# A change to a kernel

A Trainium2 kernel in raw Bass for eight cores. Each change is traced through the code before it is run; then its result is given, and at the end why.

## The inputs

From the reference program:

~~~python
kernel_name = 'mk_adaln_d1_jaxref_1024_7e81a6'
def setup_inputs(seed: int = 0):
    np.random.seed(seed)
    _w = jnp.asarray
    def _L0_attn_setup():
        import jax, jax.numpy as jnp
        import numpy as np
        K_HEADS = 16
        key = jax.random.key(seed)
        k1, k2 = jax.random.split(key)
        z = jax.random.normal(k1, (2, 2048, 1024), dtype=jnp.float32)
        W_qkv = jax.random.normal(k2, (3072, 1024), dtype=jnp.float32) * (1.0 / np.sqrt(1024))
        return {'z': z, 'W_qkv': W_qkv}
    _L0_attn_in = _L0_attn_setup()
    def _L0_ffn_setup():
        import jax, jax.numpy as jnp
        import numpy as np
        HIDDEN = 1024
        INNER = 4096
        def _weight_quant(w):
            scale = 1.0 / jnp.clip(jnp.mean(jnp.abs(w)), 1e-05)
            wq = jnp.clip(jnp.round(w * scale), -1.0, 1.0) / scale
            return w + jax.lax.stop_gradient(wq - w)
        def _act_quant(x):
            scale = 127.0 / jnp.clip(jnp.max(jnp.abs(x), axis=-1, keepdims=True), 1e-05)
            xq = jnp.clip(jnp.round(x * scale), -128.0, 127.0) / scale
            return x + jax.lax.stop_gradient(xq - x)
        def _bitlinear(x, w):
            return jnp.einsum('bsi,oi->bso', _act_quant(x), _weight_quant(w))
        key = jax.random.key(seed)
        k0, k1, k2, k3 = jax.random.split(key, 4)
        x = jax.random.normal(k0, (4, 2048, HIDDEN), dtype=jnp.float32)
        w_gate = jax.random.normal(k1, (INNER, HIDDEN), dtype=jnp.float32) / np.sqrt(HIDDEN)
        w_up = jax.random.normal(k2, (INNER, HIDDEN), dtype=jnp.float32) / np.sqrt(HIDDEN)
        w_down = jax.random.normal(k3, (HIDDEN, INNER), dtype=jnp.float32) / np.sqrt(INNER)
        return {'x': x, 'w_gate': w_gate, 'w_up': w_up, 'w_down': w_down}
    _L0_ffn_in = _L0_ffn_setup()
    _L0_c = _w((lambda *s: np.random.randn(*s).astype(np.float32) * 0.05)(8, 1024))
    _L0_wmod = _w((lambda *s: np.random.randn(*s).astype(np.float32) * 0.05)(1024, 6 * 1024) * (1024 ** -0.5))
    _d = {
        "L0_attn_z": _L0_attn_in["z"],
        "L0_attn_W_qkv": _L0_attn_in["W_qkv"],
        "L0_ffn_w_gate": _L0_ffn_in["w_gate"],
        "L0_ffn_w_up": _L0_ffn_in["w_up"],
        "L0_ffn_w_down": _L0_ffn_in["w_down"],
        "L0_c": _L0_c,
        "L0_wmod": _L0_wmod,
    }
    _x0 = _d["L0_attn_z"]
    _d["L0_attn_z"] = jax.random.normal(jax.random.fold_in(jax.random.key(seed), 1), (8, 2048, 1024), dtype=_x0.dtype)
    del _x0
    return _d
~~~

## The kernel

This version passes the check below. Parts that the changes do not touch are left out, as marked.

~~~python
import numpy as np
import concourse.bass as bass
import concourse.mybir as mybir
from collections import deque
from concourse.bass_utils import run_bass_kernel_spmd
F32 = mybir.dt.float32
BF16 = mybir.dt.bfloat16
I32 = mybir.dt.int32
FP8 = mybir.dt.float8e4
AF = mybir.ActivationFunctionType
ALU = mybir.AluOpType
AX = mybir.AxisListType.X
D, T, NH, DH, NI = 1024, 2048, 16, 64, 4096
NP = NH // 2
NDB = D // 128
RND = 1.5 * 2.0 ** 23
EPS = 1e-5
ROOT = float(127 << 22)
TOP = 320.0
NPT = 8
class Lane:
    def __init__(self, nc, eng, name):
        self.e = eng
        self.sem = nc.alloc_semaphore("done_" + name)
        self.n = 0
        self.seen = {}
    def did(self, ins):
        ins.then_inc(self.sem, 1)
        self.n += 1
        return (self.sem, self.n)
    def need(self, *toks):
        for tok in toks:
            if tok is None:
                continue
            sem, val = tok
            if self.seen.get(id(sem), 0) < val:
                self.e.wait_ge(sem, val)
                self.seen[id(sem)] = val
class Flow:
    def __init__(self, nc, name):
        self.sem = nc.alloc_semaphore("dma_" + name)
        self.n = 0
    def go(self, lane, out, in_, **kw):
        lane.e.dma_start(out=out, in_=in_, **kw).then_inc(self.sem, 16)
        self.n += 16
        return (self.sem, self.n)
    def tok(self):
        return (self.sem, self.n) if self.n else None
def build_nc():
    nc = bass.Bass("TRN2", target_bir_lowering=False)
    PE, V = Lane(nc, nc.tensor, "pe"), Lane(nc, nc.vector, "dve")
    S, G = Lane(nc, nc.scalar, "act"), Lane(nc, nc.gpsimd, "pool")
    Y = Lane(nc, nc.sync, "sp")
    def din(name, shape, dt=F32):
        return nc.dram_tensor(name, shape, dt, kind="ExternalInput").ap()
    x_d = din("x", [T, D])
    xT_d = din("xT", [D, T])
    c_d = din("c", [1, D])
    wmod_d = din("wmodT", [6 * D, D])
    wqk_d = din("wqk", [NP * 128, 2048])
    wv_d = din("wv", [4 * 128, 2048])
    wg_d = din("wg", [128, 32768])
    wu_d = din("wu", [128, 32768])
    wd_d = din("wd", [128, 32768])
    identf_d = din("identf", [128, 128])
    onesf_d = din("onesf", [128, 128])
    onesb_d = din("onesb", [128, 128], BF16)
    bswap_d = din("bswap", [128, 128], BF16)
    cst_d = din("cst", [128, 4])
    x2_d = nc.dram_tensor("x2d", [4 * NP * 128, 512], F32, kind="Internal").ap()
    td_d = nc.dram_tensor("td", [128, 32768], FP8, kind="Internal").ap()
    out_d = nc.dram_tensor("outT", [D, T], F32, kind="ExternalOutput").ap()
    base = -(-nc.sbuf_base // 32) * 32
    KB = 1024
    def at(name, kb, shape, dt):
        return nc.alloc_sbuf_tensor_at(name, shape, dt, offset=base + int(kb * KB))[:]
# ... lines 77 to 112 left out
    PT = [at("PT%d" % i, o + 2 * i, [128, 1024], BF16) for i in range(NPT)]
# ... lines 114 to 116 left out
    o = 173
    stg = [at("stg%d" % i, o + 4 * i, [128, 1024], F32) for i in range(4)]
    o = 189
    Rt = at("Rt", o, [128, 512], F32)
    Dt = at("Dt", o + 2, [128, 1024], F32)
    xr = [at("xr%d" % i, o + 6 + 2 * i, [128, 512], F32) for i in range(2)]
    sqn = [at("sqn%d" % i, o + 10 + i, [128, 512], BF16) for i in range(2)]
    yrt = at("yrt", o + 12, [128, 512], F32)
    tdo = [at("tdo%d" % i, o + 14 + i, [128, 1024], FP8) for i in range(2)]
    Dc = at("Dc", o + 16, [128, 32], F32)
# ... lines 127 to 152 left out
    psS = nc.alloc_psum_tensor("psS", [128, 2048], F32)[:]
    psV = nc.alloc_psum_tensor("psV", [128, 1024], F32)[:]
    psA, psD = psV[:, 0:512], psV[:, 512:1024]
    psP = nc.alloc_psum_tensor("psP", [128, 1024], F32)[:]
    def bankS(i):
        return psS[:, i * 512:(i + 1) * 512]
    def bankP(i):
        return psP[:, i * 512:(i + 1) * 512]
    blk = nc.Block()
    blk.__enter__()
    f_c = Flow(nc, "const")
    for dst, src in [(cst, cst_d), (ident, identf_d), (onesf, onesf_d), (onesb, onesb_d),
                     (bswap, bswap_d)]:
        f_c.go(Y, dst, src)
    t_const = f_c.go(Y, cB, bass.AP(c_d.tensor, 0, [[0, 128], [1, D]]))
    for lane in (V, S, PE, G):
        lane.need(t_const)
    t_silc = S.did(S.e.activation(cB, cB, AF.Silu))
    f_wm = [Flow(nc, "wm%d" % i) for i in range(6)]
    wm_free = [None] * 6
    wm_tok = {}
    modt = {}
    def mod_load(k):
        b = k % 6
        Y.need(wm_free[b])
        wm_tok[k] = f_wm[b].go(Y, wm[b], wmod_d[k * 128:(k + 1) * 128, :])
    mj = {"t": None}
    def mod_dot(k):
        b = k % 6
        V.need(wm_tok[k], t_silc, mj["t"])
        t = V.did(V.e.scalar_tensor_tensor(mjunk, wm[b], 1.0, cB, ALU.mult, ALU.mult,
                                           accum_out=modv[:, k:k + 1]))
        mj["t"] = wm_free[b] = modt[k] = t
    def gate_vec(dst, col):
        src = modv[:, col:col + 8]
        tq, uq = gtmp[:, 0:8], gtmp[:, 8:16]
        V.need(modt[col + 7], gate_vec_t[0])
        a = V.did(V.e.tensor_scalar(tq, src, 0.25, None, ALU.max))
        b = V.did(V.e.tensor_scalar(uq, src, -0.25, None, ALU.min))
        c_ = V.did(V.e.tensor_scalar(dst, src, 0.0, None, ALU.is_ge))
        V.need(b)
        d_ = V.did(V.e.tensor_sub(tq, tq, uq))
        V.need(d_)
        e_ = V.did(V.e.tensor_mul(dst, dst, tq))
        V.need(e_)
        gate_vec_t[0] = V.did(V.e.tensor_add(dst, dst, uq))
        return gate_vec_t[0]
    gate_vec_t = [None]
    p_free = [None, None]
    p_next = [0]
    p_one = [False]
    def take_bank(b=None):
        if b is None:
            b = 1 if p_one[0] else p_next[0] % 2
            p_next[0] += 1
        PE.need(p_free[b])
        return b
    jobs = deque()
    job_state = {"cur": None, "due": 0.0}
    def job(n, needs, mm, after, cost):
        jobs.append((n, needs, mm, after))
        job_state["due"] += cost
    def run_jobs(budget):
        used = 0.0
        while used < budget:
            if job_state["cur"] is None:
                if not jobs:
                    return used
                n, needs, mm, after = jobs.popleft()
                needs()
                job_state["cur"] = [n, 0, mm, after, take_bank()]
            cur = job_state["cur"]
            ins, cost = cur[2](cur[1], bankP(cur[4]))
            cur[1] += 1
            used += cost
            job_state["due"] -= cost
            if cur[1] == cur[0]:
                tok = PE.did(ins)
                p_free[cur[4]] = cur[3](bankP(cur[4]), tok)
                job_state["cur"] = None
        return used
    f_wqk = [Flow(nc, "wqk%d" % i) for i in range(2)]
    f_wv = Flow(nc, "wv")
    wqk_tok, wv_tok = {}, {}
    wqk_free, wv_free = [None, None], [None]
    def load_wqk(c):
        G.need(wqk_free[c % 2])
        wqk_tok[c] = f_wqk[c % 2].go(G, wqk[c % 2], wqk_d[c * 128:(c + 1) * 128, :])
    def load_wv(p):
        G.need(wv_free[0])
        wv_tok[p] = f_wv.go(G, wv, wv_d[p * 128:(p + 1) * 128, :])
    exp_tok, s_tok, av_tok = {}, {}, {}
    k_tok, q_tok, v_tok = {}, {}, {}
    sq_free = [None, None]
    sq_n = [0]
    km_tok = {}
    def half(hd):
        return slice(64 * hd, 64 * hd + 64)
    def job_qk(c, w, n):
        wt = wqk[c % 2]
        if w:
            dst = [Kz[c % 2][h][half(h), n * 512:(n + 1) * 512] for h in range(2)]
            reader = s_tok.get((c - 2) * 64 + 63)
        else:
            dst = [Qz[(4 * c + n) % 3][h][half(h), :] for h in range(2)]
            reader = s_tok.get((4 * c + n - 3) * 16 + 15)
        sb = sq_n[0] % 2
        sq_n[0] += 1
        st = {}
        def needs():
            PE.need(wqk_tok[c])
        def mm(i, bank):
            return PE.e.matmul(bank, wt[:, (w * 8 + i) * 128:(w * 8 + i + 1) * 128],
                               hA[:, i * T + n * 512:i * T + (n + 1) * 512],
                               start=(i == 0), stop=(i == 7)), 1.0
        def after(bank, tok):
            wqk_free[c % 2] = tok
            S.need(tok, sq_free[sb])
            st["sq"] = S.did(S.e.activation(sqn[sb], bank, AF.Square))
            V.need(st["sq"], reader, ones_tok)
            V.did(V.e.tensor_copy(dst[0], bank[half(0), :]))
            t = V.did(V.e.tensor_copy(dst[1], bank[half(1), :]))
            if w:
                k_tok[(c, n)] = t
            return t
        job(8, needs, mm, after, 8.0)
        def needs_n():
            PE.need(st["sq"])
        def mm_n(i, bank):
            return PE.e.matmul(bank, bswap, sqn[sb], start=True, stop=True), 1.0
        def after_n(bank, tok):
            sq_free[sb] = tok
            V.need(tok)
            if w:
                t = V.did(V.e.reduce_max(nkm[:, n:n + 1], bank, axis=AX))
                if n == 3:
                    V.need(t)
                    a = V.did(V.e.reduce_max(nkm[:, 4:5], nkm[:, 0:4], axis=AX))
                    V.need(a)
                    a = V.did(V.e.tensor_scalar(nkm[:, 5:6].bitcast(I32),
                                                nkm[:, 4:5].bitcast(I32), 0.5, ROOT,
                                                ALU.mult, ALU.add))
                    V.need(a)
                    km_tok[c] = V.did(V.e.tensor_scalar(nkm[:, 6 + c % 2:7 + c % 2], nkm[:, 5:6],
                                                        -1.0, None, ALU.mult))
                return t
            t = V.did(V.e.tensor_scalar(yrt.bitcast(I32), bank.bitcast(I32), 0.5, ROOT,
                                        ALU.mult, ALU.add))
            V.need(t, km_tok[c])
            col = nkm[:, 6 + c % 2:7 + c % 2]
            qz = Qz[(4 * c + n) % 3]
            V.did(V.e.tensor_scalar(qz[0][64:65, :], yrt[64:65, :], col[64:65, :], TOP,
                                    ALU.mult, ALU.add))
            q_tok[(c, n)] = V.did(V.e.tensor_scalar(qz[1][0:1, :], yrt[0:1, :], col[0:1, :], TOP,
                                                    ALU.mult, ALU.add))
            return t
        return lambda: job(1, needs_n, mm_n, after_n, 1.0)
    def job_v(p, u):
        def needs():
            PE.need(wv_tok[p])
        def mm(i, bank):
            k, db = i // 8, i % 8
            kt = 2 * u + k
            return PE.e.matmul(bank[:, k * 256:(k + 1) * 256],
                               hA[:, db * T + kt * 128:db * T + (kt + 1) * 128],
                               wv[:, db * 256:(db + 1) * 256],
                               start=(db == 0), stop=(db == 7)), 0.5
        def after(bank, tok):
            wv_free[0] = tok
            for j in range(2):
                c = 2 * p + j
                V.need(tok, av_tok.get((c - 3) * 64 + 63), ones_tok)
                dst = Vt[c % 3][:, u * 512:(u + 1) * 512].rearrange(
                    "p (k h e) -> p k h e", k=2, h=2)[:, :, :, 0:64]
                src = bank.rearrange("p (k j h e) -> p k j h e", k=2, j=2, h=2)[:, :, j, :, :]
                t = V.did(V.e.tensor_copy(dst, src))
                v_tok[(c, u)] = t
            return t
        job(16, needs, mm, after, 8.0)
    for i in range(3):
        G.did(G.e.memset(Vt[i], 1.0))
    for i in range(3):
        for h in range(2):
            G.did(G.e.memset(Qz[i][h], 0.0))
    for i in range(2):
        for h in range(2):
            ones_tok = G.did(G.e.memset(Kz[i][h], 0.0))
            G.need(ones_tok)
            row = 64 * (1 - h)
            ones_tok = G.did(G.e.memset(Kz[i][h][row:row + 1, :], 1.0))
            G.need(ones_tok)
    load_wqk(0)
    load_wv(0)
    load_wqk(1)
    f_x = [Flow(nc, "x%d" % i) for i in range(8)]
    x_tok, x_free = {}, [None] * 8
    def x_load(t):
        Y.need(x_free[t % 8])
        x_tok[t] = f_x[t % 8].go(Y, xin[t % 8], x_d[t * 128:(t + 1) * 128, :])
    for k in range(6):
        mod_load(k)
    for t in range(4):
        x_load(t)
    bankS_free = [None] * 4
    bns_t = [None]
    stat_t, norm_t = {}, {}
    def stats(n):
# ... lines 360 to 373 left out
        bns_t[0] = stat_t[n] = V.did(V.e.scalar_tensor_tensor(
            rstd[:, 8:12], mu4, -1.0, rstd[:, 4:8], ALU.mult, ALU.mult))
    def normalize(n):
        S.need(stat_t[n])
        for i in range(4):
            xs = xin[(n * 4 + i) % 8]
            norm_t[n] = S.did(S.e.activation(xs, xs, AF.Identity, scale=rstd[:, 4 + i:5 + i],
                                             bias=rstd[:, 8 + i:9 + i]))
    def turn(n):
        PE.need(norm_t[n])
        last = [None, None]
        for db in range(8):
            b = db % 4
# ... lines 387 to 392 left out
            dst = hA[:, db * T + n * 512:db * T + (n + 1) * 512]
            if db % 2 or db == 4:
                S.need(tp, t_avec)
                bankS_free[b] = last[0] = S.did(S.e.activation(
                    dst, bankS(b), AF.Identity, scale=avec[:, db:db + 1], bias=modv[:, db:db + 1]))
            else:
                V.need(tp, t_avec)
                bankS_free[b] = last[1] = V.did(V.e.tensor_scalar(
                    dst, bankS(b), avec[:, db:db + 1], modv[:, db:db + 1], ALU.mult, ALU.add))
        for i in range(4):
            x_free[(n * 4 + i) % 8] = tp
# ... lines 404 to 406 left out
        if n == 1:
            for k in range(16, 22):
                mod_load(k)
        PE.need(last[0], last[1])
    def project(n):
        norm_k = job_qk(0, 1, n)
        job_v(0, 2 * n)
        norm_k()
        norm_q = job_qk(0, 0, 0) if n == 3 else None
        job_v(0, 2 * n + 1)
        if norm_q:
            norm_q()
        run_jobs(1e9)
# ... lines 420 to 424 left out
    stats(0)
    normalize(0)
    for k in range(12, 16):
        mod_dot(k - 6)
        mod_load(k)
    for k in range(10, 16):
        mod_dot(k)
    V.need(modt[15])
    t_avec = V.did(V.e.tensor_scalar(avec, modv[:, 8:16], 1.0, None, ALU.add))
    turn(0)
    for n in range(4):
        if n < 3:
            stats(n + 1)
            normalize(n + 1)
        project(n)
        if n < 3:
            turn(n + 1)
    f_st = [Flow(nc, "stg%d" % i) for i in range(4)]
    st_free = [None] * 4
    st_n = [0]
    tern_tok = {}
    mean_tok = [None, None, None]
    p1_last = [None]
    f_td = [Flow(nc, "tdo%d" % i) for i in range(2)]
    bg = deque()
    def piece_mean(m, k):
        src = (wg_d, wu_d, wd_d)[m]
        st = {}
        def load():
            b = st["b"] = st_n[0] % 4
            st_n[0] += 1
            Y.need(st_free[b])
            st["t"] = f_st[b].go(Y, stg[b], src[:, k * 1024:(k + 1) * 1024])
        def red():
            b = st["b"]
            V.need(st["t"])
            st_free[b] = mean_tok[m] = V.did(V.e.reduce_sum(
                macc[:, m * 32 + k:m * 32 + k + 1], stg[b], axis=AX, apply_absolute_value=True))
        return load, [red]
    def piece_tern(m, k):
        src = (wg_d, wu_d, wd_d)[m]
        st = {}
        def load():
            b = st["b"] = st_n[0] % 4
            st_n[0] += 1
            Y.need(st_free[b])
            st["t"] = f_st[b].go(Y, stg[b], src[:, k * 1024:(k + 1) * 1024])
        def p1():
            b = st["b"]
            G.need(st["t"], scale_tok[m])
            t = G.did(G.e.tensor_scalar(stg[b], stg[b], mstat[:, 4 * m + 1:4 * m + 2], RND,
                                        ALU.mult, ALU.add))
            G.need(t)
            st["p1"] = G.did(G.e.tensor_scalar(stg[b], stg[b], RND + 1.0, RND - 1.0,
                                               ALU.min, ALU.max))
        def p2():
            b = st["b"]
            if m < 2:
                dst = (tg, tu)[m][:, k * 1024:(k + 1) * 1024]
            else:
                dst = tdo[k % 2]
                V.need(f_td[k % 2].tok())
            V.need(st["p1"])
            if m == 0:
                V.need(x_free[7])
            t = V.did(V.e.tensor_scalar(dst, stg[b], -RND, None, ALU.add, saturate=False))
            st_free[b] = tern_tok[(m, k)] = t
            if m == 2:
                Y.need(t)
                f_td[k % 2].go(Y, td_d[:, k * 1024:(k + 1) * 1024], tdo[k % 2])
        return load, [p1, p2]
    scale_tok = [None, None, None]
    def job_scale(m):
        ms = mstat[:, 4 * m:4 * m + 4]
        def needs():
            V.need(mean_tok[m])
            t = V.did(V.e.reduce_sum(ms[:, 2:3], macc[:, m * 32:(m + 1) * 32], axis=AX))
            PE.need(t)
        def mm(i, bank):
            return PE.e.matmul(bank[:, 0:1], onesf, ms[:, 2:3], start=True, stop=True), 0.5
        def after(bank, tok):
            V.need(tok)
            t = V.did(V.e.tensor_scalar(ms[:, 0:1], bank[:, 0:1], 1.0 / (NI * D), 1e-5,
                                        ALU.mult, ALU.max))
            V.need(t)
            scale_tok[m] = V.did(V.e.reciprocal(ms[:, 1:2], ms[:, 0:1]))
            return t
        jobs.appendleft((1, needs, mm, after))
        job_state["due"] += 0.5
    def piece_mod(k):
        return (lambda: mod_load(k)), [lambda: mod_dot(k)]
    def vec_b():
        V.need(modt[39])
        vb_tok[0] = V.did(V.e.tensor_scalar(bvec, modv[:, 32:40], 1.0, None, ALU.add))
    vb_tok = [None]
    gv_tok = {}
    for m in range(2):
        for k in range(32):
            bg.append(piece_mean(m, k))
    bg.append((lambda: None, [lambda: job_scale(0)]))
    for k in range(24, 48):
        bg.append(piece_mod(k))
    bg.append((lambda: job_scale(1), [vec_b]))
    for m in range(2):
        for k in range(32):
            bg.append(piece_tern(m, k))
    for k in range(32):
        bg.append(piece_mean(2, k))
    bg.append((lambda: None, [lambda: job_scale(2)]))
    for k in range(32):
        bg.append(piece_tern(2, k))
    later = deque()
    def bg_tick(step, start=None):
        for _ in range(len(later)):
            when, part = later.popleft()
            if when <= step:
                part()
            else:
                later.append((when, part))
        if start and bg:
            load, parts = bg.popleft()
            load()
            for i, part in enumerate(parts):
                later.append((step + start + 3 * i, part))
    f_xr = [Flow(nc, "xr%d" % i) for i in range(2)]
    f_x2 = [Flow(nc, "x2s%d" % i) for i in range(2)]
    xr_tok = {}
    x2_tok = {}
    av_free = [None]
    den_free = [None]
    s_free = [None, None]
    def load_xr(g):
        c, q = g // 4, g % 4
        b = g % 2
        Y.need(f_x2[b].tok())
        xr_tok[g] = f_xr[b].go(Y, xr[b], xT_d[c * 128:(c + 1) * 128, q * 512:(q + 1) * 512])
    def emit_scores(s):
        g, kt = s // 16, s % 16
        c, q = g // 4, g % 4
        b = s % 2
        PE.need(s_free[b], k_tok[(c, kt // 4)], q_tok[(c, q)])
        for hd in range(2):
            ins = PE.e.matmul(bankS(2 * b + hd), Kz[c % 2][hd][:, kt * 128:(kt + 1) * 128],
                              Qz[g % 3][hd], start=True, stop=True)
        s_tok[s] = PE.did(ins)
    def emit_exp(s):
        b = s % 2
        S.need(s_tok[s], av_tok.get(s - NPT))
        exp_tok[s] = s_free[b] = S.did(S.e.activation(
            PT[s % NPT], psS[:, b * 1024:(b + 1) * 1024], AF.Exp, scale=0.125))
    def emit_av(s):
        g, kt = s // 16, s % 16
        c = g // 4
        if kt == 0:
            PE.need(av_free[0])
        PE.need(exp_tok[s], v_tok[(c, kt // 2)])
        for hd in range(2):
            vo = (kt * 2 + hd) * 128
            ins = PE.e.matmul((psA, psD)[hd], Vt[c % 3][:, vo:vo + 128],
                              PT[s % NPT][:, hd * 512:(hd + 1) * 512],
                              start=(kt == 0), stop=(kt == 15))
        av_tok[s] = PE.did(ins)
        if kt == 15:
            finish_group(g)
    rest = deque()
    def finish_group(g):
        lo, hi = slice(0, 64), slice(64, 128)
        V.need(av_tok[g * 16 + 15])
        t = V.did(V.e.transpose(Dt[hi, :], psV[hi, :]))
        V.need(t)
        t = V.did(V.e.reciprocal(Dc[hi, :], Dt[hi, :].rearrange("p (j i) -> p j i", i=32)[:, :, 0]))
        V.need(t)
        rest.append(lambda: divide(g, t))
    def divide(g, t):
        lo, hi = slice(0, 64), slice(64, 128)
        t = V.did(V.e.transpose(Dt[hi, :].rearrange("p (j i) -> p j i", i=32),
                                Dc[hi, :].unsqueeze(2).broadcast_to([64, 32, 32])))
        V.need(t)
        V.did(V.e.tensor_tensor(Rt[lo, :], psA[lo, :], Dt[hi, 0:512], ALU.mult))
        t = V.did(V.e.tensor_tensor(Rt[hi, :], psD[lo, :], Dt[hi, 512:1024], ALU.mult))
        av_free[0] = den_free[0] = t
        rest.append(lambda: add_residual(g, t))
    def add_residual(g, t):
        c, q = g // 4, g % 4
        b = g % 2
        V.need(t, xr_tok[g], gv_tok["a"])
        t = V.did(V.e.scalar_tensor_tensor(xr[b], Rt, gav[:, c:c + 1], xr[b], ALU.mult, ALU.add))
        Y.need(t)
        x2_tok[(c, q)] = f_x2[b].go(Y, x2_d[(q * NP + c) * 128:(q * NP + c + 1) * 128, :], xr[b])
        if g + 2 < 32:
            load_xr(g + 2)
    f_x2n = Flow(nc, "x2n")
    hq_tok, hq_free = {}, [None, None]
    al_tok = {}
    ln = {"x2n_free": None, "lb": [None, None], "lq": [None, None], "lam": None, "dg1": None}
    al_free = [None, None]
    def bc3(ap2, rep):
        return ap2.unsqueeze(1).broadcast_to([128, rep, ap2.shape[1]])
    def norm2_stages(g):
        q, off = g // 2, (g % 2) * 256
        st = {}
        x3 = x2n.rearrange("p (c t) -> p c t", c=8)
        def load():
            for c in range(NP):
                Y.need(x2_tok[(c, q)])
            Y.need(ln["x2n_free"], wqk_free[0], wqk_free[1])
            src = bass.AP(x2_d.tensor, q * NP * 128 * 512 + off,
                          [[512, 128], [128 * 512, NP], [1, 256]])
            st["x"] = f_x2n.go(Y, x3, src)
        def cast(j):
            def f():
                b = j % 2
                S.need(st["x"], ln["lb"][b], ln["lq"][b])
                S.e.activation(lb[b], x2n[:, j * 512:(j + 1) * 512], AF.Copy)
                st["c%d" % j] = S.did(S.e.activation(lq[b], x2n[:, j * 512:(j + 1) * 512],
                                                     AF.Square))
            return f
        def stat(j):
            def f():
# ... lines 644 to 648 left out
                for k in range(2):
                    PE.e.matmul(bank[:, 0:256], onesb, lb[b][:, k * 256:(k + 1) * 256],
                                start=(j == 0 and k == 0), stop=False)
                for k in range(2):
                    ins = PE.e.matmul(bank[:, 256:512], onesb, lq[b][:, k * 256:(k + 1) * 256],
                                      start=False, stop=(j == 3 and k == 1))
                ln["lb"][b] = ln["lq"][b] = st["mm"] = PE.did(ins)
            return f
        def var():
            bank = bankP(st["b"])
            V.need(st["mm"])
            t = V.did(V.e.tensor_scalar(lmu, bank[:, 0:256], 1.0 / D, None, ALU.mult))
            V.need(t)
            t = V.did(V.e.tensor_mul(lrs, lmu, lmu))
            V.need(t)
            t = V.did(V.e.scalar_tensor_tensor(lvr, bank[:, 256:512], 1.0 / D, lrs,
                                               ALU.mult, ALU.subtract))
            p_free[st["b"]] = t
            S.need(t)
            st["sd"] = S.did(S.e.activation(lvr, lvr, AF.Sqrt, bias=cst[:, 0:1]))
        def apply1():
            V.need(st["sd"])
            t = V.did(V.e.reciprocal(lrs, lvr))
            V.need(t)
            a = V.did(V.e.tensor_mul(lmu, lmu, lrs))
            t = V.did(V.e.tensor_tensor(x3, x3, bc3(lrs, 8), ALU.mult))
            V.need(a, t)
            st["n"] = V.did(V.e.tensor_tensor(x3, x3, bc3(lmu, 8), ALU.subtract))
        def affine():
            S.need(st["n"], vb_tok[0])
            for c in range(8):
                sl = x2n[:, c * 256:(c + 1) * 256]
                t = S.did(S.e.activation(sl, sl, AF.Identity, scale=bvec[:, c:c + 1],
                                         bias=modv[:, 24 + c:25 + c]))
            st["h"] = t
        def absmax():
            V.need(st["h"], ln["lam"])
            st["am"] = V.did(V.e.tensor_reduce(lam, x2n.rearrange("p (c t) -> p t c", c=8),
                                               AX, ALU.max, apply_absolute_value=True))
        def maxT():
            b = st["b2"] = take_bank(0)
# ... lines 690 to 699 left out
            V.need(t)
            t = V.did(V.e.tensor_scalar(mm1, mm1, EPS, None, ALU.max))
            V.need(t)
            t = V.did(V.e.reciprocal(sc1[:, 0:2], mm1))
            V.need(t)
            t = V.did(V.e.tensor_scalar(sc1[:, 0:2], sc1[:, 0:2], 127.0, None, ALU.mult))
            V.need(scale_tok[0])
            t = V.did(V.e.tensor_scalar(sc1[:, 2:4], mm1, mstat[:, 0:1], 1.0 / 127.0,
                                        ALU.mult, ALU.mult))
            V.need(t, ln["dg1"])
            for k in range(4):
                t = V.did(V.e.tensor_scalar(dg1[:, k * 128:(k + 1) * 128], ident,
                                            sc1[:, k:k + 1], None, ALU.mult))
            st["dg"] = t
        def spread():
# ... lines 715 to 718 left out
                                  dg1[:, k * 128:(k + 1) * 128], start=True, stop=True)
            ln["dg1"] = t = PE.did(ins)
            V.need(t, al_free[g % 2])
            al_tok[g] = V.did(V.e.tensor_copy(alB[g % 2], bankP(b)[:, 256:512]))
            V.need(st["h"])
            t = V.did(V.e.tensor_tensor(x3, x3, bc3(bankP(b)[:, 0:256], 8), ALU.mult))
            p_free[b] = t
            V.need(t, hq_free[g % 2])
            hq_tok[g] = ln["x2n_free"] = V.did(V.e.tensor_scalar(
                hq[g % 2], x2n, RND, RND, ALU.add, ALU.subtract))
        return [load, lambda: None, cast(0), cast(1),
                lambda: (stat(0)(), cast(2)()), lambda: (stat(1)(), cast(3)()),
                stat(2), stat(3), var, apply1, affine, absmax, maxT, spread]
    gv = {"done": False}
    load_xr(0)
    load_xr(1)
    for k in range(16, 24):
        mod_dot(k)
        if k < 18:
            mod_load(k + 6)
    gv_tok["a"] = gate_vec(gav, 16)
    def queue_group(c, q):
        todo = [(c, 0, q + 1)] if q < 3 else []
        if c + 1 < NP:
            todo += [(c + 1, 1, n) for n in ((0,), (1,), (2, 3), ())[q]]
            todo += [(c + 1, 0, 0)] if q == 3 else []
        more = [((c + 1) // 2, 2 * q + u) for u in range(2)] if c % 2 and c + 1 < NP else []
        norm = None
        for t in todo:
            nxt = job_qk(*t)
            if norm:
                norm()
            norm = nxt
        for i, t in enumerate(more):
            job_v(*t)
            if norm and i == 0:
                norm()
                norm = None
        if norm:
            norm()
    LAST = 32 * 16
    av_due = deque(range(LAST))
    def due(s):
        return (s // 16) * 16 + 5.5 + 0.76 * (s % 16)
    side = deque()
    step = 0
    while av_due:
        s = step
        if s < LAST:
            g, kt = s // 16, s % 16
            c, q = g // 4, g % 4
            if kt == 0:
                run_jobs(1e9)
                queue_group(c, q)
                if q == 3 and c + 2 < NP:
                    load_wqk(c + 2)
                if q == 0 and c % 2 == 0 and c + 2 < NP:
                    load_wv((c + 2) // 2)
            emit_scores(s)
            emit_exp(s)
        while av_due and due(av_due[0]) <= s and av_due[0] <= s - 2:
            emit_av(av_due.popleft())
        if s < LAST:
            run_jobs(job_state["due"] / max(1, 15 - kt))
        if rest:
            rest.popleft()()
        if s >= 31 * 16:
            if not side and (0 not in hq_tok) and not gv["done"]:
                gv["done"] = True
                p_one[0] = True
                side.extend(norm2_stages(0))
            if side:
                side.popleft()()
        bg_tick(s, 7 if (s % 16) in (0, 3, 5, 8, 11, 13) else None)
        step += 1
    while rest:
        rest.popleft()()
    while side:
        side.popleft()()
    for _ in range(30):
        bg_tick(step)
        step += 1
    run_jobs(1e9)
    gv_tok["b"] = gate_vec(gbv, 40)
    f_dt = [Flow(nc, "dt%d" % i) for i in range(4)]
    f_xo = [Flow(nc, "xo%d" % i) for i in range(3)]
    f_out = [Flow(nc, "out%d" % i) for i in range(3)]
    dt_tok, xo_tok = {}, {}
    dt_free = [None] * 4
    g_free, u_free = [None, None], [None, None]
    sg_free = [None, None, None]
    gup_tok = {}
    mab_tok = {}
    gq_tok = {}
    gq_free = [None, None]
    gm_tok, gm_free = {}, [None, None]
    ff = {"s2": None, "s2free": None, "vq": [None, None], "mab_free": None, "dg2": None,
          "mab1": None}
    att_end = [av_tok[LAST - 1], exp_tok[LAST - 1], st_free]
    def run_side(n):
        for _ in range(n):
            if side:
                side.popleft()()
    def emit_A(g, hook):
        gb = gup[g % 2]
        PE.need(hq_tok[g])
        if g == 0:
            PE.need(exp_tok[LAST - 1], exp_tok[LAST - 2])
            V.need(f_x2[0].tok(), f_x2[1].tok())
        def second(i):
            b = i % 2
            V.need(st_a[i][1], st_a[i][0])
            if i == 0:
                V.need(gq_free[g % 2])
            gs = gb[:, i * 512:(i + 1) * 512]
            t = V.did(V.e.tensor_tensor(gs, sg[i % 3], bankS(2 + b), ALU.mult))
            u_free[b] = t
            gup_tok[(g, i)] = t
            S.need(t)
            st_b[i] = S.did(S.e.activation(sg[i % 3], gs, AF.Abs))
        def third(i):
            V.need(st_b[i])
            if i == 0:
                V.need(ff["mab_free"])
                t = V.did(V.e.tensor_copy(mab, sg[i % 3]))
            else:
                V.need(mab_tok[g])
                t = V.did(V.e.tensor_max(mab, mab, sg[i % 3]))
            sg_free[i % 3] = mab_tok[g] = t
        st_b = {}
        st_a = {}
        for i in range(16):
# ... lines 851 to 871 left out
            ty = V.did(V.e.tensor_tensor(
                sg[i % 3].rearrange("p (o t) -> p o t", o=2),
                bankS(b).rearrange("p (o t) -> p o t", o=2), bc3(alB[g % 2], 2), ALU.mult))
            g_free[b] = al_free[g % 2] = ty
            S.need(ty)
# ... lines 877 to 885 left out
    def quant_stages(g):
        gb, gqb = gup[g % 2], gq[g % 2]
        st = {}
        def comb():
            V.need(mab_tok[g], ff["mab1"])
            st["m"] = ff["mab_free"] = V.did(V.e.tensor_max(mab1, mab[:, 0:256], mab[:, 256:512]))
        def maxT():
# ... lines 893 to 903 left out
            V.need(t)
            t = V.did(V.e.tensor_scalar(m2, m2, EPS, None, ALU.max))
            V.need(t)
            t = V.did(V.e.reciprocal(s2, m2))
            V.need(t)
            t = V.did(V.e.tensor_scalar(s2, s2, 127.0, None, ALU.mult))
            a = V.did(V.e.tensor_mul(gm, m2, m1[:, 2 * g:2 * g + 2]))
            V.need(a, scale_tok[1], scale_tok[2])
            a = V.did(V.e.tensor_scalar(gm, gm, mstat[:, 4:5], mstat[:, 8:9], ALU.mult, ALU.mult))
            V.need(a)
            a = V.did(V.e.tensor_scalar(gm, gm, 1.0 / (127.0 * 127.0), None, ALU.mult))
            V.need(a, ff["dg2"])
            for k in range(4):
                t = V.did(V.e.tensor_scalar(dg2[:, k * 128:(k + 1) * 128], ident,
                                            sc2[:, 2 + k:3 + k], None, ALU.mult))
            st["dg"] = t
        def spread():
            b = take_bank(1)
            PE.need(st["dg"])
            for k in range(4):
                ins = PE.e.matmul(bankP(b)[:, k * 128:(k + 1) * 128], onesf,
                                  dg2[:, k * 128:(k + 1) * 128], start=True, stop=True)
            ff["dg2"] = t = PE.did(ins)
            V.need(t, gm_free[g % 2])
            st["s2"] = V.did(V.e.tensor_copy(s2B, bankP(b)[:, 0:256]))
            p_free[b] = gm_tok[g] = V.did(V.e.tensor_copy(gmB[g % 2], bankP(b)[:, 256:512]))
        def quant(i):
            def f():
                b = i % 2
                V.need(st["s2"], ff["vq"][b])
                t = V.did(V.e.tensor_tensor(
                    vq[b].rearrange("p (o t) -> p o t", o=2),
                    gb[:, i * 512:(i + 1) * 512].rearrange("p (o t) -> p o t", o=2),
                    bc3(s2B, 2), ALU.mult))
                S.need(t)
                t = S.did(S.e.activation(vq[b], vq[b], AF.Identity, bias=cst[:, 1:2]))
                S.need(t)
                ff["vq"][b] = gq_tok[(g, i)] = S.did(S.e.activation(
                    gqb[:, i * 1024:i * 1024 + 512], vq[b], AF.Identity, bias=cst[:, 2:3]))
# ... lines 943 to 962 left out
    def emit_C(g, hook, nxt):
        gqb = gq[g % 2]
        for dp in range(4):
# ... lines 966 to 968 left out
            for k in range(2):
# ... lines 970 to 972 left out
                for oc in range(32):
                    if k == 0 and oc % 2 == 0:
                        PE.need(gq_tok[(g, oc // 2)])
                    ins = PE.e.matmul(bank[:, k * 256:(k + 1) * 256],
# ... lines 977 to 986 left out
            for k in range(2):
                d = 2 * dp + k
                t = V.did(V.e.scalar_tensor_tensor(
                    ot[b][:, k * 256:(k + 1) * 256], bank[:, k * 256:(k + 1) * 256],
                    gbv[:, d:d + 1], gmB[g % 2], ALU.mult, ALU.mult))
            (av_free, den_free)[b][0] = gm_free[g % 2] = t
            tok, xb = xo_tok[(g, dp)]
            G.need(t, tok)
            t = G.did(G.e.tensor_tensor(xo[xb], xo[xb], ot[b], ALU.add))
            cp["ot"][b] = t
            Y.need(t)
# ... lines 998 to 1001 left out
    def hook_A(i):
        run_side(2)
        if bg or later:
            bg_tick(step + 6 * hook_n[0], 5 if bg else None)
            run_jobs(1e9)
            hook_n[0] += 1
    hook_n = [0]
    def drain_side():
        while side:
            side.popleft()()
    def mixed(a, b):
        a, b = deque(a), deque(b)
        while a or b:
            if a:
                side.append(a.popleft())
            if b:
                side.append(b.popleft())
    def next_loads(g):
        def nxt(dp):
            if dp < 3:
                c_loads(g, dp + 1)
            elif g < 7:
                c_loads(g + 1, 0)
        return nxt
# ... lines 1026 to 1029 left out
    emit_A(1, hook_A)
    while bg or later:
        hook_A(0)
    c_loads(0, 0)
    for g in range(1, 8):
        drain_side()
        mixed(quant_stages(g), norm2_stages(g + 2) if g + 2 < 8 else [])
        emit_C(g - 1, lambda _: run_side(1), next_loads(g - 1))
        if g < 7:
# ... lines 1039 to 1046 left out
def kernel(L0_attn_z, L0_attn_W_qkv, L0_ffn_w_gate, L0_ffn_w_up, L0_ffn_w_down,
# ... lines 1048 to 1051 left out
    B = z.shape[0]
    ac = np.ascontiguousarray
    W = np.asarray(L0_attn_W_qkv, f32).reshape(NP, 2, 3, DH, NDB, 128)
    W = W.transpose(2, 0, 5, 4, 1, 3).reshape(3, NP, 128, NDB, 128)
    wqk = ac(np.stack([W[0], W[1]], axis=2).reshape(NP * 128, 2048))
    wv = ac(W[2].reshape(4, 2, 128, NDB, 128).transpose(0, 2, 3, 1, 4).reshape(4 * 128, 2048))
    def ffn_in(w):
        return ac(np.asarray(w, f32).reshape(32, 128, NDB, 128).transpose(3, 0, 2, 1)
                  .reshape(128, 32768))
# ... lines 1061 to 1065 left out
    shared = {
# ... lines 1067 to 1070 left out
        "cst": np.tile(np.array([[EPS, RND, -RND, 0.0]], f32), (128, 1)),
    }
    if "nc" not in _cache:
        _cache["nc"] = build_nc()
    nc = _cache["nc"]
    in_maps = []
    for b in range(B):
# ... lines 1078 to 1080 left out
        m["c"] = ac(np.asarray(L0_c[b], f32).reshape(1, D))
        in_maps.append(m)
    res = run_bass_kernel_spmd(nc, in_maps, core_ids=list(range(B)))
    out = np.stack([ac(np.asarray(r["outT"]).T) for r in res.results])
    return out.astype(np.float32)
~~~

## The check

Each version is built for the chip and then run in the instruction-level simulator with its race detector on. The run must end, and the outputs must be finite and agree with the reference within bounds. A version can fail by a data race, a semaphore race, a deadlock, NaN or inf, wrong values, a read of memory that it has not written, or a refusal by the build. The simulator fills memory that was never written with NaN and refuses most reads of bytes that still belong to an earlier tile.

## Change 1, to the kernel above

~~~diff
--- before.py
+++ after.py
@@ -17,6 +17,7 @@
 EPS = 1e-5
 ROOT = float(127 << 22)
 TOP = 320.0
+BANK_GAP = 2
 NPT = 8
 class Lane:
     def __init__(self, nc, eng, name):
@@ -199,12 +200,13 @@
         return gate_vec_t[0]
     gate_vec_t = [None]
     p_free = [None, None]
-    p_next = [0]
+    p_end = [-9, -9]
+    now = [0]
+    p_order = []
     p_one = [False]
     def take_bank(b=None):
         if b is None:
-            b = 1 if p_one[0] else p_next[0] % 2
-            p_next[0] += 1
+            b = 1 if p_one[0] or p_end[1] < p_end[0] else 0
         PE.need(p_free[b])
         return b
     jobs = deque()
@@ -218,6 +220,8 @@
             if job_state["cur"] is None:
                 if not jobs:
                     return used
+                if budget < 1e6 and now[0] - min(p_end) < BANK_GAP:
+                    return used
                 n, needs, mm, after = jobs.popleft()
                 needs()
                 job_state["cur"] = [n, 0, mm, after, take_bank()]
@@ -229,6 +233,8 @@
             if cur[1] == cur[0]:
                 tok = PE.did(ins)
                 p_free[cur[4]] = cur[3](bankP(cur[4]), tok)
+                p_end[cur[4]] = now[0] if budget < 1e6 else now[0] + 1e-3 * len(p_order)
+                p_order.append(cur[4])
                 job_state["cur"] = None
         return used
     f_wqk = [Flow(nc, "wqk%d" % i) for i in range(2)]
@@ -246,6 +252,7 @@
     sq_free = [None, None]
     sq_n = [0]
     km_tok = {}
+    yrt_free, tern_row = [None], [None]
     def half(hd):
         return slice(64 * hd, 64 * hd + 64)
     def job_qk(c, w, n):
@@ -296,15 +303,18 @@
                     km_tok[c] = V.did(V.e.tensor_scalar(nkm[:, 6 + c % 2:7 + c % 2], nkm[:, 5:6],
                                                         -1.0, None, ALU.mult))
                 return t
+            V.need(yrt_free[0])
             t = V.did(V.e.tensor_scalar(yrt.bitcast(I32), bank.bitcast(I32), 0.5, ROOT,
                                         ALU.mult, ALU.add))
-            V.need(t, km_tok[c])
+            G.need(t, km_tok[c], tern_row[0])
             col = nkm[:, 6 + c % 2:7 + c % 2]
             qz = Qz[(4 * c + n) % 3]
-            V.did(V.e.tensor_scalar(qz[0][64:65, :], yrt[64:65, :], col[64:65, :], TOP,
-                                    ALU.mult, ALU.add))
-            q_tok[(c, n)] = V.did(V.e.tensor_scalar(qz[1][0:1, :], yrt[0:1, :], col[0:1, :], TOP,
-                                                    ALU.mult, ALU.add))
+            G.need(yrt_free[0])
+            a = G.did(G.e.tensor_scalar(qz[0][64:65, :], yrt[64:65, :], col[64:65, :], TOP,
+                                        ALU.mult, ALU.add))
+            G.need(a)
+            q_tok[(c, n)] = yrt_free[0] = G.did(G.e.tensor_scalar(
+                qz[1][0:1, :], yrt[0:1, :], col[0:1, :], TOP, ALU.mult, ALU.add))
             return t
         return lambda: job(1, needs_n, mm_n, after_n, 1.0)
     def job_v(p, u):
@@ -471,12 +481,12 @@
             st["t"] = f_st[b].go(Y, stg[b], src[:, k * 1024:(k + 1) * 1024])
         def p1():
             b = st["b"]
-            G.need(st["t"], scale_tok[m])
+            G.need(st["t"], scale_tok[m], yrt_free[0])
             t = G.did(G.e.tensor_scalar(stg[b], stg[b], mstat[:, 4 * m + 1:4 * m + 2], RND,
                                         ALU.mult, ALU.add))
             G.need(t)
-            st["p1"] = G.did(G.e.tensor_scalar(stg[b], stg[b], RND + 1.0, RND - 1.0,
-                                               ALU.min, ALU.max))
+            st["p1"] = tern_row[0] = G.did(G.e.tensor_scalar(
+                stg[b], stg[b], RND + 1.0, RND - 1.0, ALU.min, ALU.max))
         def p2():
             b = st["b"]
             if m < 2:
@@ -534,10 +544,12 @@
     for k in range(32):
         bg.append(piece_tern(2, k))
     later = deque()
+    rest, rest_end = deque(), [-9]
     def bg_tick(step, start=None):
+        quiet = not rest and step > rest_end[0] + 1
         for _ in range(len(later)):
             when, part = later.popleft()
-            if when <= step:
+            if when <= step and quiet:
                 part()
             else:
                 later.append((when, part))
@@ -586,7 +598,6 @@
         av_tok[s] = PE.did(ins)
         if kt == 15:
             finish_group(g)
-    rest = deque()
     def finish_group(g):
         lo, hi = slice(0, 64), slice(64, 128)
         V.need(av_tok[g * 16 + 15])
@@ -765,6 +776,7 @@
     while av_due:
         s = step
         if s < LAST:
+            now[0] = s
             g, kt = s // 16, s % 16
             c, q = g // 4, g % 4
             if kt == 0:
@@ -782,6 +794,7 @@
             run_jobs(job_state["due"] / max(1, 15 - kt))
         if rest:
             rest.popleft()()
+            rest_end[0] = s
         if s >= 31 * 16:
             if not side and (0 not in hq_tok) and not gv["done"]:
                 gv["done"] = True
@@ -789,7 +802,7 @@
                 side.extend(norm2_stages(0))
             if side:
                 side.popleft()()
-        bg_tick(s, 7 if (s % 16) in (0, 3, 5, 8, 11, 13) else None)
+        bg_tick(s, 9 if (s % 16) in (0, 3, 5, 8, 11, 13) else None)
         step += 1
     while rest:
         rest.popleft()()
~~~

### Trace

1. Hunks in the diff's order.
   - `BANK_GAP = 2`: a new constant.
   - `take_bank`: picks a psP bank by `p_end` instead of by parity.
   - `run_jobs`: refuses to open a job when `now[0] - min(p_end) < 2` under a finite budget, and records `p_end` and `p_order` at each job's end.
   - `yrt_free`, `tern_row`: new token holders.
   - `after_n` (q branch): two row writes into Qz move from V to G, and `q_tok` becomes a G token.
   - `p1`: one more G wait, and `tern_row` is recorded.
   - `bg_tick`: parts run only when `quiet`. `rest` moves up and `rest_end` is new.
   - Main loop: sets `now[0]` and `rest_end[0]`. The start delay goes from 7 to 9, which touches stg[0..3], `st_free` and `f_st`.

2. Bank choice. Could two jobs share a bank without a wait? `PE.need(p_free[b])` still precedes every use, whatever `b` is.
   - First trips: `p_end` is [-9,-9], so bank 0. It then becomes 0.0, so bank 1. Next, bank 1 ends at 0.001, so bank 0. This alternates.
   - With two equal integer ends bank 0 is taken, and its `p_free` is waited on.
   - `p_free` holds the V token from `after`. In `job_qk`, V first waits on `st["sq"]`, so the scalar read is covered too.
   
   The choice is safe.

3. Does the gap starve a needed job? At `kt == 0`, `run_jobs(1e9)` bypasses the gap and drains `jobs`. The keys `k_tok`, `q_tok` and `v_tok` for group g are therefore set before `emit_scores(16g)`. At s=496 `queue_group(7,3)` adds nothing. `p_one` sends later jobs to bank 1, again through `p_free`.

4. Row writes on G. The operands are `yrt[64:65]`, `col[64:65]` and `qz[0][64:65]`, then partition 0 for all three, all in SBUF. The op is the form `p1` already issues on G, with a pointer scalar and an immediate. No PSUM operand reaches G; the `bank` read stays on V. The operands are legal.

5. Ordering of those writes.
   - RAW on yrt and nkm: `G.need(t, km_tok[c], ...)`.
   - WAR on Qz against PE: V waited on `reader` before the copies, and `t` comes later on V, so G inherits it.
   - The V copies for PE: `q_tok` is a G increment issued after G waited on V's later count, so PE inherits them as well.
   - WAR on yrt: `V.need(yrt_free[0])` stands before V's next write, and the token is the second G op, which itself waits on `a`.

6. nkm column `6 + c % 2` is rewritten by V for chunk c+2. Has G finished reading it for (c,3)? Job (c+1,0,0) runs `V.need(yrt_free[0])` holding the (c,3) token. It is queued at (c,3), while the c+2 value is formed by work queued at (c+1,2). V has waited by then, so this closes.

7. Deadlock through G and V? Every token is made before a `need` names it in emission order, so these waits form no cycle.

8. Now the delay. A stage load does `b = st_n[0] % 4`, `Y.need(st_free[b])`, then a DMA into `stg[b]`. `st_free[b]` is set only when `red` (or `p2`) is emitted. So piece n's last part must be emitted before piece n+4's load. Starts fall at 0,3,5,8,11,13 mod 16. The distance to the fourth next start is 11 from 0 (to 11), 10 from 3 (to 13), 11 from 5 (to 16), 11 from 8 (to 19), 10 from 11 (to 21) and 11 from 13 (to 24). The old values give `red` at +7 and `p2` at +10. Parts run before the load within a tick, so 10 fits. The new values give `red` at +9 and `p2` at +12.

9. When is `quiet` false? `due(15)` = 5.5 + 11.4 = 16.9, so `emit_av(15)` comes at step 17 and `finish_group(0)` appends divide.
   - Step 17: divide is popped, add_residual is appended, `rest_end` = 17, and `rest` is not empty.
   - Step 18: add_residual is popped, `rest_end` = 18, and 18 > 19 is false.
   - Step 19: 19 > 19 is false.
   - Step 20: 20 > 19 is true.
   
   Parts due at 17, 18 or 19 run at 20.

10. Mean pieces by hand. Starts at steps 0,3,5,8 give pieces 0..3 in stg0..stg3, with reds due at 9, 12, 14 and 17. Pieces 4,5,6 start at 11,13,16, with reds 0,1,2 emitted at 9,12,14, which fits. Piece 3's red (due 17) is held to step 20. Piece 7 starts at step 19 with b = 7 % 4 = 3. `st_free[3]` is still None there, so `Y.need(None)` emits no wait, and the second DMA into stg3 is queued.

11. Does another wait on Y order that DMA? The last V token Y waits on is in `add_residual` at step 18, `Y.need(t)`. V's `red` of piece 3 is emitted after that at step 20, so the token does not cover it. Nor had any lane waited on piece 3's `f_st[3]` value 16 before step 19, since its only waiter is that same `red`. The DMA of piece 7 is therefore unordered with V's `reduce_sum` read of stg3. The Trainium skill's DMA page says two DMAs on one queue are not ordered in completion, and sharing Y's queue does not help against V's read.

12. The ternary pieces also fail. `p2` at +12 comes after the load at +10 or +11, so Y waits only on an older token while G and V still work in place on `stg[b]`.

13. After the main loop, `rest` is empty and the quiet test soon passes. `hook_A` uses starts of 5 with spacing 6, so parts come at +5 and +8 against a reload at +24. No fault arises there.

14. Weighing. The bank choice, the G rows and the nkm column hold by their waits. The staging ring breaks at step 19, on every schedule, because the wait that should protect stg3 is never emitted. The overwrite is met as conflicting accesses to stg3. Wrong means and scales could follow but come later. The forecast is a data race on the stg buffer.

Verdict before the run: it fails with a data race (chance of passing: 3 in 100).

### Result

The version failed with a data race.

~~~text
RaceCondition: Single-core race (core 0)
WRITE(stg3_109) without proper synchronization with prior op READ(stg3_109) which is DVE instruction #151, but this WRITE is only synchronized with DVE instructions through #148. The current op is SDMA packets on HWDGE queue of SP (qSPDynamicHW) engines 0,1,2,3,4,5,6,7,8,9,10,11,12,13,14,15 (#57 on engine 0).
Prior Instruction I-1178 : DVE TensorReduce out=[dt.float32@macc_57_set+3:[[96, 128], [1, 1]]] in=[dt.float32@stg3_109_set:[[1024, 128], [1, 1024]]] op=AluOpType.add axis=AxisListType.X apply_absolute_value=True  update:S[done_dve]++1
Current Instruction I-1165 :  SP DMACopy out=[dt.float32@stg3_109_set:[[1024, 128], [1, 1024]]] in=[dt.float32@wg_set+7168:[[32768, 128], [1, 1024]]] queue=qSPDynamicHW mode=Copy oob_is_err=True cce_op=AluOpType.bypass single_packet=False ant_dge_precooked=True  update:S[dma_stg3]+=16
~~~

## Trying a fix

Steps 10 and 11 found it: I-1165, source wg+7168, is piece 7's load into stg3; I-1178, output macc+3, is piece 3's red, DVE #151, while Y knows only #148. Every part must be emitted by its buffer's reload, including step 12's p2.

~~~diff
--- before.py
+++ after.py
@@ -550,5 +550,5 @@
         for _ in range(len(later)):
             when, part = later.popleft()
-            if when <= step and quiet:
+            if when <= step and (quiet or start):
                 part()
             else:
@@ -558,5 +558,5 @@
             load()
             for i, part in enumerate(parts):
-                later.append((step + start + 3 * i, part))
+                later.append((step + start + i, part))
     f_xr = [Flow(nc, "xr%d" % i) for i in range(2)]
     f_x2 = [Flow(nc, "x2s%d" % i) for i in range(2)]
~~~

Starts reusing a stage buffer lie at least 10 steps apart. Now red and p1 fall due at +9 and p2 at +10, and a starting tick first runs all due parts, so st_free is set before each load. Pieces and start times stay unchanged: job_scale(2) is queued at 505 and served at 506, before p1 at 508. The risk is a second fault in the Pool row writes or bank choice, whose waits hold on paper. Chance of passing: 85 in 100.

The patched version passed the check.

The pass confirms that every stage slot's last part is now emitted by its reload; the patched version was not run on a chip. The patch cures the fault. It gives up part of the change, since due parts run at a starting tick even when `quiet` is false; and `p2` falls due one step after `p1`, not three. Neither hunk was tested alone. `p1` still assumes a set `scale_tok[m]`; a `None` there would be skipped.

## Why change 1 failed

A slot's reader must be emitted before `Y.need(st_free[b])`, because `need` skips `None` and covers nothing newer than the token it is given. Before the change `red` came at +7 and `p2` at +10 with no hold, within the shortest reuse distance of 10 steps. The Trainium skill's DMA page says semaphore waits happen on the issuing sequencer, so with no wait emitted nothing holds the DMA back. A chip could overwrite stg3 under the reader.

The trace in hindsight. Step 10 decided it, with steps 8 and 9 supplying the arithmetic. The result settles the piece 3 and piece 7 pair on stg3. Steps 12 and 13 have a false detail. Step 12 says G and V "work in place on `stg[b]`"; only G does, in `p1`, while V's `p2` reads `stg[b]` and writes `dst`, which is still a conflict with the reload. Step 13 says "parts come at +5 and +8". Those are due times; `hook_A` ticks every 6, so the parts run at +6 and +12, still before the reload at +24. Step 12's ternary overrun follows from the printed code but no run showed it by itself. The patched version removes it as well, with `p2` due at +10 and no hold at a starting tick. No deciding step rested on left-out lines.

To carry over. When a change delays or holds back the part that sets a slot's free token, recount each part's emission step against the reload of the same slot, including steps where the hold applies. Where a slot has been used and its token is still None or stale at the reload, treat it as no wait for that use, unless another wait on the reloading lane covers its last reader.
